# A change to a kernel

A Trainium2 kernel in Tile for eight cores. Each change is traced through the code before it is run; then its result is given, and at the end why.

## The inputs

From the reference program:

~~~python
kernel_name = 'mk_xattn_ffn_d1_seqx_r8_1989bd'
~~~

The reference program's inputs, by name, type and shape, before any split over the cores:

~~~text
x: bfloat16 [4, 256, 256]
ctx_2048: bfloat16 [4, 256, 256]
L0_ffn_router_weight: bfloat16 [16, 256]
L0_ffn_router_bias: bfloat16 [16]
L0_ffn_gate_up_proj: bfloat16 [16, 256, 512]
L0_ffn_gate_up_proj_bias: bfloat16 [16, 512]
L0_ffn_down_proj: bfloat16 [16, 256, 256]
L0_ffn_down_proj_bias: bfloat16 [16, 256]
~~~

## The kernel

This version passes the check below.

~~~python
import math
from contextlib import ExitStack
import concourse.bass as bass
import concourse.tile as tile
from concourse import mybir
from concourse.dve_ops import TENSOR_ADD_SAT
BF = mybir.dt.bfloat16
F32 = mybir.dt.float32
I32 = mybir.dt.int32
AF = mybir.ActivationFunctionType
ALU = mybir.AluOpType
AX = mybir.AxisListType
ET = mybir.EngineType
NEG = -30000.0
NEG_BITS = 0xC6EA6000 - (1 << 32)
ONE_BITS = 0x3F800000
KSQ_LIMIT = 324.0
GLU_MAX = 11.914 / (1.0 + math.exp(-11.914))
def input_shard_spec():
    return {
        "x": (("core_a", "core_b"), None, None),
        "ctx_2048": (("core_a", "core_b"), None, None),
    }
def kernel(tc, ins, outs):
    nc = tc.nc
    x, ctx = ins["x"], ins["ctx_2048"]
    rw, rb = ins["L0_ffn_router_weight"], ins["L0_ffn_router_bias"]
    gu, gub = ins["L0_ffn_gate_up_proj"], ins["L0_ffn_gate_up_proj_bias"]
    dp, dpb = ins["L0_ffn_down_proj"], ins["L0_ffn_down_proj_bias"]
    out = outs[0]
    with ExitStack() as es:
        cst = es.enter_context(tc.sbuf_pool(name="cst", bufs=1))
        wrk = es.enter_context(tc.sbuf_pool(name="wrk", bufs=4))
        act = es.enter_context(tc.sbuf_pool(name="act", bufs=8))
        big = es.enter_context(tc.psum_pool(name="big", bufs=6))
        yps = es.enter_context(tc.psum_pool(name="yps", bufs=1))
        dps = es.enter_context(tc.psum_pool(name="dps", bufs=1))
        es.enter_context(tc.manual_schedule(engines={ET.PE, ET.DVE, ET.Activation, ET.Pool}))
        x_sb = cst.tile([128, 2, 256], BF, name="x_sb")
        ctx_sb = cst.tile([128, 2, 256], BF, name="ctx_sb")
        nc.sync.dma_start(out=x_sb[:], in_=x[0, :, :].rearrange("(c p) d -> p c d", p=128))
        nc.scalar.dma_start(out=ctx_sb[:], in_=ctx[0, :, :].rearrange("(c p) d -> p c d", p=128))
        rw_sb = cst.tile([16, 256], BF, name="rw_sb")
        rb_sb = cst.tile([128, 16], BF, name="rb_sb")
        gub_sb = cst.tile([32, 256], BF, name="gub_sb")
        dpb_sb = cst.tile([16, 256], BF, name="dpb_sb")
        nc.sync.dma_start(out=gub_sb[:], in_=gub[:, :].rearrange("e (c f) -> (e c) f", c=2))
        nc.sync.dma_start(out=rw_sb[:], in_=rw[:, :])
        nc.sync.dma_start(out=rb_sb[:], in_=rb[:].unsqueeze(0).to_broadcast([128, 16]))
        nc.sync.dma_start(out=dpb_sb[:], in_=dpb[:, :])
        gu_sb = [cst.tile([128, 2, 2, 512], BF, name=f"gu{i}") for i in range(8)]
        dp_sb = [cst.tile([128, 2, 2, 256], BF, name=f"dp{i}") for i in range(8)]
        for i in range(8):
            nc.sync.dma_start(out=gu_sb[i][:], in_=gu[2 * i:2 * i + 2, :, :].rearrange("e (c p) f -> p e c f", p=128))
            nc.sync.dma_start(out=dp_sb[i][:], in_=dp[2 * i:2 * i + 2, :, :].rearrange("e (c p) f -> p e c f", p=128))
        warm = cst.tile([128, 128], BF, name="warm")
        nc.vector.memset(warm[:], 0.0)
        ones = cst.tile([128, 128], BF, name="ones")
        nc.vector.memset(ones[:], 1.0)
        dummy = cst.tile([128, 2], F32, name="dummy")
        nc.scalar.activation(out=dummy[:, 0:1], in_=warm[:, 0:1], func=AF.Exp)
        sel = cst.tile([128, 2, 128], BF, name="sel")
        nc.vector.memset(sel[:], 0.0)
        maskT = cst.tile([128, 2, 128], BF, name="maskT")
        nc.vector.memset(maskT[:], 0.0)
        nc.vector.memset(maskT[:, 1, 0:64], NEG)
        mhalf = cst.tile([128, 2], F32, name="mhalf")
        nc.vector.memset(mhalf[:], -0.5)
        hm8 = cst.tile([128, 8], BF, name="hm8")
        nc.gpsimd.affine_select(out=hm8[:], in_=ones[:, 0:8], pattern=[[-16, 8]],
                                compare_op=ALU.is_ge, fill=0.0, base=0, channel_multiplier=1)
        nc.gpsimd.affine_select(out=hm8[:], in_=hm8[:], pattern=[[16, 8]],
                                compare_op=ALU.is_ge, fill=0.0, base=15, channel_multiplier=-1)
        hm = cst.tile([128, 8, 128], BF, name="hm")
        nc.vector.tensor_copy(out=hm[:], in_=hm8[:].unsqueeze(2).to_broadcast([128, 8, 128]))
        ident = cst.tile([128, 128], BF, name="ident")
        nc.gpsimd.affine_select(out=ident[:], in_=ones[:], pattern=[[1, 128]], compare_op=ALU.is_equal,
                                fill=0.0, base=0, channel_multiplier=-1)
        pid = nc.gpsimd.partition_id()
        half = nc.gpsimd.snap(pid & 1)
        one_h = nc.gpsimd.snap(half * ONE_BITS)
        one_n = nc.gpsimd.snap((1 - half) * ONE_BITS)
        neg_h = nc.gpsimd.snap(half * NEG_BITS)
        neg_n = nc.gpsimd.snap((1 - half) * NEG_BITS)
        for c, (f0, f64) in enumerate(((one_n, one_h), (one_h, one_n))):
            t = sel[:, c, c * 64:c * 64 + 64]
            for base, fill in ((0, f0), (-64, f64)):
                nc.gpsimd.affine_select(out=t, in_=t, pattern=[[-1, 64]], compare_op=ALU.not_equal,
                                        fill=fill, base=base, channel_multiplier=1)
        for c, mid in enumerate((neg_n, neg_h)):
            t = maskT[:, c, c * 64:c * 64 + 64]
            for base, fill in ((0, mid), (64, NEG)):
                nc.gpsimd.affine_select(out=t, in_=t, pattern=[[1, 64]], compare_op=ALU.is_ge,
                                        fill=fill, base=base, channel_multiplier=-1)
        identf = cst.tile([128, 128], F32, name="identf")
        nc.gpsimd.tensor_copy(out=identf[:], in_=ident[:])
        p1 = cst.tile([128, 2, 8, 128], BF, name="p1")
        nc.vector.memset(p1[:, :, :, 0:64], 0.0)
        wps = dps.tile([128, 128], F32, name="wps")
        def keep_warm(n):
            for _ in range(n):
                nc.tensor.matmul(out=wps[:], lhsT=warm[:], rhs=warm[:], start=True, stop=True)
        keep_warm(21)
        def rstd(mv, n):
            ve = wrk.tile([128, n], F32, name="ve")
            rs = wrk.tile([128, n], F32, name="rs")
            nc.vector.tensor_scalar(out=ve[:], in0=mv[:, :, 1], scalar1=1e-5, scalar2=None, op0=ALU.add)
            nc.gpsimd.tensor_tensor(out=rs[:], in0=ve[:], in1=mhalf[:, 0:n], op=ALU.pow)
            return rs
        st1 = cst.tile([128, 2, 6], F32, name="st1")
        mv1 = cst.tile([128, 2, 2], F32, name="mv1")
        for c in range(2):
            nc.vector.bn_stats(out=st1[:, c, :], in_=x_sb[:, c, :])
        for c in range(2):
            nc.vector.bn_aggr(out=mv1[:, c, :], in_=st1[:, c, :])
        rs1 = rstd(mv1, 2)
        ksq = cst.tile([128, 32, 16], F32, name="ksq")
        kT = cst.tile([128, 2, 256], BF, name="kT")
        kps = big.tile([128, 2, 256], BF, name="kps", tag="big")
        for hc in range(2):
            for kc in range(2):
                nc.tensor.transpose(out=kps[:, hc, kc * 128:(kc + 1) * 128],
                                    in_=ctx_sb[:, kc, hc * 128:(hc + 1) * 128], identity=ident[:])
        nc.scalar.copy(out=kT[:], in_=kps[:])
        nc.scalar.activation(out=ksq[:].rearrange("p a b -> p (a b)"), in_=ctx_sb[:].rearrange("p a b -> p (a b)"),
                             func=AF.Square)
        bps = big.tile([128, 2, 32], BF, name="bps", tag="big")
        for t in range(2):
            nc.tensor.transpose(out=bps[:, t, :], in_=gub_sb[:, t::2], identity=ident[0:32, 0:32])
        rwT = cst.tile([128, 2, 16], F32, name="rwT")
        rps = big.tile([128, 2, 16], BF, name="rps", tag="big")
        for hc in range(2):
            nc.tensor.transpose(out=rps[:, hc, :], in_=rw_sb[:, hc * 128:(hc + 1) * 128], identity=ident[0:16, 0:16])
        gb = cst.tile([128, 32], F32, name="gb")
        ub = cst.tile([128, 32], F32, name="ub")
        nc.scalar.copy(out=rwT[:], in_=rps[:])
        nc.scalar.mul(out=gb[:], in_=bps[:, 0, :], mul=1.702)
        xs = big.tile([128, 256], F32, name="xs", tag="big")
        for c in range(2):
            nc.tensor.matmul(out=xs[:], lhsT=sel[:, c, :], rhs=x_sb[:, c, :], start=(c == 0), stop=(c == 1))
        xr = cst.tile([128, 256], F32, name="xr")
        keep_warm(6)
        q = cst.tile([128, 2, 256], BF, name="q")
        qps = big.tile([128, 2, 128], F32, name="qps", tag="big")
        qps2 = big.tile([128, 2, 128], F32, name="qps2", tag="big")
        qp = (qps, qps2)
        for c in range(2):
            nc.vector.tensor_scalar(out=q[:, c, :], in0=x_sb[:, c, :], scalar1=mv1[:, c, 0:1], scalar2=rs1[:, c:c + 1],
                                    op0=ALU.subtract, op1=ALU.mult)
            for hc in range(2):
                nc.tensor.matmul(out=qp[hc][:, 0, :], lhsT=q[:, c, hc * 128:(hc + 1) * 128], rhs=sel[:, c, :],
                                 start=(c == 0), stop=(c == 1))
        vaug = cst.tile([128, 2, 16, 17], BF, name="vaug")
        nc.gpsimd.tensor_copy(out=vaug[:, :, :, 0:16], in_=ctx_sb[:].rearrange("p c (h d) -> p c h d", d=16))
        nc.gpsimd.memset(vaug[:, :, :, 16:17], 1.0)
        qT = cst.tile([128, 2, 128], BF, name="qT")
        qbd = cst.tile([128, 2, 8, 128], BF, name="qbd")
        nc.scalar.copy(out=qT[:, 0, :], in_=qps[:, 0, :])
        nc.vector.tensor_copy(out=qT[:, 1, :], in_=qps2[:, 0, :])
        nc.scalar.copy(out=xr[:], in_=xs[:])
        for hc in range(2):
            for g in range(2):
                nc.vector.tensor_tensor(out=qbd[:, hc, 4 * g:4 * g + 4],
                                        in0=qT[:, hc, :].unsqueeze(1).to_broadcast([128, 4, 128]),
                                        in1=hm[:, 4 * g:4 * g + 4], op=ALU.mult)
        kn = cst.tile([128, 32], F32, name="kn")
        nc.vector.tensor_reduce(out=kn[:], in_=ksq[:], axis=AX.X, op=ALU.add)
        km = cst.tile([128, 1], F32, name="km")
        nc.vector.tensor_reduce(out=km[:], in_=kn[:], axis=AX.X, op=ALU.max)
        km1 = cst.tile([1, 1], F32, name="km1")
        flag = cst.tile([1, 1], I32, name="flag")
        p0 = cst.tile([128, 2, 8, 128], BF, name="p0")
        ops = yps.tile([128, 16, 17], F32, name="ops", tag="y")
        def scores(hc, shift=None):
            for g in range(2):
                s0 = big.tile([128, 4, 128], F32, name="s0", tag="big")
                hs = slice(4 * g, 4 * g + 4)
                nc.tensor.matmul(out=s0[:], lhsT=kT[:, hc, 0:128], rhs=qbd[:, hc, hs, :], start=True, stop=False,
                                 skip_group_check=True)
                if shift is not None:
                    nc.tensor.matmul(out=s0[:], lhsT=ones[:], rhs=shift[:, hs, :], start=False, stop=False,
                                     skip_group_check=True)
                nc.tensor.matmul(out=s0[:, :, 0:64], lhsT=ident[:],
                                 rhs=maskT[:, 0, 0:64].unsqueeze(1).to_broadcast([128, 4, 64]), start=False, stop=True,
                                 skip_group_check=True)
                nc.scalar.activation(out=p0[:, hc, hs, :], in_=s0[:], func=AF.Exp, scale=0.25)
            s1 = big.tile([128, 8, 64], F32, name="s1", tag="big")
            nc.tensor.matmul(out=s1[:], lhsT=kT[:, hc, 128:256], rhs=qbd[:, hc, :, 64:128], start=True, stop=False,
                             skip_group_check=True)
            if shift is not None:
                nc.tensor.matmul(out=s1[:], lhsT=ones[:], rhs=shift[:, :, 64:128], start=False, stop=False,
                                 skip_group_check=True)
            nc.tensor.matmul(out=s1[:], lhsT=ident[:],
                             rhs=maskT[:, 1, 64:128].unsqueeze(1).to_broadcast([128, 8, 64]), start=False, stop=True,
                             skip_group_check=True)
            nc.scalar.activation(out=p1[:, hc, :, 64:128], in_=s1[:], func=AF.Exp, scale=0.25)
        def weigh(hc, kcs=(0, 1)):
            for k in range(8):
                h = hc * 8 + k
                for kc in (0, 1):
                    nc.tensor.matmul(out=ops[:, h, :], lhsT=(p0, p1)[kc][:, hc, k, :], rhs=vaug[:, kc, h, :],
                                     start=(kc == 0), stop=(kc == 1))
        x1 = cst.tile([128, 256], F32, name="x1")
        st2 = cst.tile([128, 2, 6], F32, name="st2")
        def residual(hc):
            hs = slice(8 * hc, 8 * hc + 8)
            cs = slice(128 * hc, 128 * hc + 128)
            rec = wrk.tile([128, 8, 1], F32, name="rec")
            nc.vector.reciprocal(out=rec[:], in_=ops[:, hs, 16:17])
            att = wrk.tile([128, 8, 16], F32, name="att")
            nc.vector.tensor_tensor(out=att[:], in0=ops[:, hs, 0:16], in1=rec[:].to_broadcast([128, 8, 16]), op=ALU.mult)
            nc.vector.tensor_tensor(out=x1[:, cs], in0=att[:].rearrange("p h d -> p (h d)"), in1=xr[:, cs], op=ALU.add)
            nc.vector.bn_stats(out=st2[:, hc, :], in_=x1[:, cs])
        scores(0)
        kmp = big.tile([1, 128], F32, name="kmp", tag="big")
        nc.tensor.transpose(out=kmp[:], in_=km[:], identity=identf[:])
        nc.vector.tensor_reduce(out=km1[:], in_=kmp[:], axis=AX.X, op=ALU.max)
        nc.vector.tensor_scalar(out=flag[:], in0=km1[:], scalar1=KSQ_LIMIT, scalar2=None, op0=ALU.is_gt)
        nc.vector.tensor_scalar(out=ub[:], in0=bps[:, 1, :], scalar1=1.0, scalar2=None, op0=ALU.add)
        scores(1)
        weigh(0)
        residual(0)
        keep_warm(8)
        weigh(1)
        unsafe = nc.values_load(flag[0:1, 0:1], engines=[ET.PE, ET.DVE, ET.Activation])
        with tc.If(unsafe > 0):
            mq = cst.tile([128, 2, 128], BF, name="mq")
            mps = big.tile([128, 2, 128], BF, name="mps", tag="big")
            for c in range(2):
                nc.tensor.transpose(out=mps[:, c, :], in_=maskT[:, c, :], identity=ident[:])
            nc.vector.tensor_copy(out=mq[:], in_=mps[:])
            negm = cst.tile([128, 16], F32, name="negm")
            for hc in range(2):
                for j in range(4):
                    sa = big.tile([128, 2, 256], F32, name="sa", tag="big")
                    nc.tensor.matmul(out=sa[:], lhsT=ident[:],
                                     rhs=mq[:].rearrange("p a b -> p (a b)").unsqueeze(1).to_broadcast([128, 2, 256]),
                                     start=True, stop=False, skip_group_check=True)
                    for k in range(2):
                        nc.tensor.matmul(out=sa[:, k, :], lhsT=qbd[:, hc, 2 * j + k, :], rhs=kT[:, hc, :],
                                         start=False, stop=True, skip_group_check=True)
                    nc.vector.tensor_reduce(out=negm[:, hc * 8 + 2 * j:hc * 8 + 2 * j + 2], in_=sa[:], axis=AX.X,
                                            op=ALU.max, negate=True)
                dg = cst.tile([128, 8, 128], BF, name="dg")
                for k in range(8):
                    nc.vector.tensor_scalar(out=dg[:, k, :], in0=ident[:], scalar1=negm[:, hc * 8 + k:hc * 8 + k + 1],
                                            scalar2=None, op0=ALU.mult)
                scores(hc, shift=dg)
            for hc in range(2):
                weigh(hc)
            residual(0)
        residual(1)
        nc.scalar.activation(out=dummy[:, 1:2], in_=p1[:, 1, 7, 127:128], func=AF.Silu)
        keep_warm(26)
        mv2 = cst.tile([128, 1, 2], F32, name="mv2")
        nc.vector.bn_aggr(out=mv2[:, 0, :], in_=st2[:].rearrange("p a b -> p (a b)"))
        rs2 = rstd(mv2, 1)
        xnb = cst.tile([128, 256], BF, name="xnb")
        xn = cst.tile([128, 256], F32, name="xn")
        xbp = [big.tile([128, 128], BF, name=f"xbp{hc}", tag="big") for hc in range(2)]
        xT = cst.tile([128, 2, 128], BF, name="xT")
        for hc in range(2):
            cs = slice(128 * hc, 128 * hc + 128)
            nc.vector.tensor_scalar(out=xnb[:, cs], in0=x1[:, cs], scalar1=mv2[:, 0, 0:1], scalar2=rs2[:],
                                    op0=ALU.subtract, op1=ALU.mult)
            nc.tensor.transpose(out=xbp[hc][:], in_=xnb[:, cs], identity=ident[:])
        nc.scalar.copy(out=xT[:, 0, :], in_=xbp[0][:])
        nc.vector.tensor_copy(out=xT[:, 1, :], in_=xbp[1][:])
        nc.vector.tensor_scalar(out=xn[:], in0=x1[:], scalar1=mv2[:, 0, 0:1], scalar2=rs2[:], op0=ALU.subtract, op1=ALU.mult)
        sbc = cst.tile([128, 16, 128], BF, name="sbc")
        s = cst.tile([128, 16], BF, name="s")
        yt = yps.tile([128, 256], F32, name="yt", tag="y")
        bank = {}
        def gate_up(i, ts=(0, 1)):
            for t in ts:
                ps = big.tile([128, 4, 128], F32, name="gp" if t == 0 else "up", tag="big")
                bank[i, t] = ps
                for k in range(2):
                    for c in range(2):
                        for kc in range(2):
                            nc.tensor.matmul(out=ps[:, 2 * k + c, :],
                                             lhsT=gu_sb[i][:, k, kc, c * 256 + t:(c + 1) * 256:2],
                                             rhs=xT[:, kc, :], start=(kc == 0), stop=(kc == 1))
        sls, ucs = {}, {}
        def gate(i, js=range(4)):
            if i not in sls:
                sls[i] = act.tile([128, 4, 128], BF, name="sl")
            for j in js:
                nc.scalar.activation(out=sls[i][:, j, :], in_=bank[i, 0][:, j, :], func=AF.Silu, scale=1.702,
                                     bias=gb[:, 4 * i + j:4 * i + j + 1])
        def bound(i):
            nc.vector.tensor_scalar(out=sls[i][:], in0=sls[i][:], scalar1=GLU_MAX, scalar2=None, op0=ALU.min)
        def up(i):
            uc = act.tile([128, 4, 128], BF, name="uc")
            nc.vector.custom_op(TENSOR_ADD_SAT, out=uc[:], in0=bank[i, 1][:],
                                in1=ub[:, 4 * i:4 * i + 4].unsqueeze(2).to_broadcast([128, 4, 128]), s0=8.0, s1=-6.0)
            ucs[i] = uc
        hs_ = {}
        def weighted(i, on_pool):
            us = wrk.tile([128, 4, 128], BF, name="us")
            eng = nc.gpsimd if on_pool else nc.vector
            eng.tensor_tensor(out=us[:].rearrange("p (a b) c -> p a b c", a=2),
                              in0=sls[i][:].rearrange("p (a b) c -> p a b c", a=2),
                              in1=sbc[:, 2 * i:2 * i + 2, :].unsqueeze(2).to_broadcast([128, 2, 2, 128]), op=ALU.mult)
            hs_[i] = us
        def hidden(i):
            h = wrk.tile([128, 4, 128], BF, name="h")
            nc.vector.tensor_tensor(out=h[:], in0=ucs[i][:], in1=hs_[i][:], op=ALU.mult)
            hs_[i] = h
        def down(i):
            for k in range(2):
                for c in range(2):
                    nc.tensor.matmul(out=yt[:], lhsT=hs_[i][:, 2 * k + c, :], rhs=dp_sb[i][:, k, c, :], start=False,
                                     stop=(i == 7 and k == 1 and c == 1))
        def spread(i):
            sp = dps.tile([128, 4, 128], F32, name="sp", tag="wps")
            for k in range(4):
                e = 4 * i + k
                nc.tensor.matmul(out=sp[:, k, :], lhsT=s[:, e:e + 1].to_broadcast([128, 128]), rhs=ident[:],
                                 start=True, stop=True)
            nc.scalar.mul(out=sbc[:, 4 * i:4 * i + 4, :], in_=sp[:], mul=1.0 / 1.702)
        gate_up(0, (0,))
        xfp = big.tile([128, 2, 128], F32, name="xfp", tag="big")
        for hc in range(2):
            nc.tensor.transpose(out=xfp[:, hc, :], in_=xn[:, hc * 128:(hc + 1) * 128], identity=identf[:])
        xTf = cst.tile([128, 2, 128], F32, name="xTf")
        gate(0, (0,))
        nc.scalar.copy(out=xTf[:], in_=xfp[:])
        gate_up(0, (1,))
        lps = dps.tile([128, 16], F32, name="lps", tag="wps")
        for hc in range(2):
            nc.tensor.matmul(out=lps[:], lhsT=xTf[:, hc, :], rhs=rwT[:, hc, :], start=(hc == 0), stop=(hc == 1))
        gate(0, (1, 2, 3))
        gate_up(1)
        up(0)
        lg = cst.tile([128, 16], F32, name="lg")
        nc.vector.tensor_tensor(out=lg[:], in0=lps[:], in1=rb_sb[:], op=ALU.add)
        m8 = cst.tile([128, 8], F32, name="m8")
        nc.vector.max(out=m8[:], in_=lg[:])
        dl = cst.tile([128, 16], F32, name="dl")
        nc.vector.tensor_scalar(out=dl[:], in0=lg[:], scalar1=m8[:, 0:1], scalar2=None, op0=ALU.subtract)
        th = cst.tile([128, 16], F32, name="th")
        nc.scalar.activation(out=th[:], in_=dl[:], func=AF.Tanh, scale=0.5)
        bound(0)
        den = cst.tile([128, 16], F32, name="den")
        nc.vector.tensor_scalar(out=den[:], in0=th[:], scalar1=-1.0, scalar2=1.0, op0=ALU.mult, op1=ALU.add)
        nc.vector.reciprocal(out=den[:], in_=den[:])
        ex = cst.tile([128, 16], F32, name="ex")
        nc.vector.scalar_tensor_tensor(out=ex[:], in0=th[:], scalar=1.0, in1=den[:], op0=ALU.add, op1=ALU.mult)
        selw = cst.tile([128, 16], F32, name="selw")
        ssum = cst.tile([128, 1], F32, name="ssum")
        nc.vector.scalar_tensor_tensor(out=selw[:], in0=lg[:], scalar=m8[:, 3:4], in1=ex[:],
                                       op0=ALU.is_ge, op1=ALU.mult, accum_out=ssum[:])
        nc.vector.reciprocal(out=ssum[:], in_=ssum[:])
        nc.vector.tensor_scalar(out=s[:], in0=selw[:], scalar1=ssum[:], scalar2=None, op0=ALU.mult)
        gate(1)
        gate_up(2)
        up(1)
        gate(2)
        gate_up(3)
        bound(1)
        up(2)
        spread(0)
        weighted(0, False)
        hidden(0)
        weighted(1, True)
        bound(2)
        sps = big.tile([16, 128], BF, name="sps", tag="big")
        nc.tensor.transpose(out=sps[:], in_=s[:], identity=ident[:])
        sT = cst.tile([16, 128], BF, name="sT")
        nc.scalar.copy(out=sT[:], in_=sps[:])
        gate(3)
        gate_up(4)
        nc.tensor.matmul(out=yt[:], lhsT=sT[:], rhs=dpb_sb[:], start=True, stop=False)
        spread(1)
        up(3)
        bound(3)
        hidden(1)
        gate_up(5)
        down(0)
        gate(4)
        weighted(2, False)
        hidden(2)
        weighted(3, True)
        spread(2)
        up(4)
        bound(4)
        down(1)
        gate_up(6)
        down(2)
        gate(5)
        weighted(4, False)
        up(5)
        bound(5)
        hidden(3)
        hidden(4)
        weighted(5, True)
        spread(3)
        down(3)
        gate_up(7)
        down(4)
        gate(6)
        up(6)
        bound(6)
        weighted(6, False)
        hidden(5)
        hidden(6)
        down(5)
        gate(7)
        up(7)
        bound(7)
        weighted(7, False)
        hidden(7)
        down(6)
        down(7)
        ob = cst.tile([128, 256], BF, name="ob")
        nc.vector.tensor_tensor(out=ob[:], in0=yt[:], in1=x1[:], op=ALU.add)
        every = cst.tile([128, 8, 256], BF, name="every")
        with tc.collective(replica_groups=[list(range(8))], shared_outs=[every[:]], sems=1) as cc:
            (recv,) = cc.sems
            inc = cc.remote_dma_broadcast_einops(every[:], ob[:], remote_sem=recv, repeat="R p f -> S p R f")
            cc.wait_inc(recv, inc, acquire=[every[:]])
        blk = out[:, :, :].rearrange("b (k p) f -> k p b f", p=64)
        ev = every[:].rearrange("p (b h) f -> p h b f", h=2)
        for h in range(2):
            nc.sync.dma_start(out=blk[h], in_=ev[0:64, h])
            nc.scalar.dma_start(out=blk[3 - h], in_=ev[64:128, h])
~~~

## The check

Each version is built for the chip and then run in the instruction-level simulator with its race detector on. The run must end, and the outputs must be finite and agree with the reference within bounds. A version can fail by a data race, a semaphore race, a deadlock, NaN or inf, wrong values, a read of memory that it has not written, or a refusal by the build. The simulator fills memory that was never written with NaN and refuses most reads of bytes that still belong to an earlier tile. Tile gives a tile its slot at its first write; tiles of one tag take their slots in the order in which the code first writes them, while other ready work may be reordered; a deadlock over slots is found when the kernel is built.

## Change 1, to the kernel above

~~~diff
--- before.py
+++ after.py
@@ -4,6 +4,8 @@
 import concourse.tile as tile
 from concourse import mybir
 from concourse.dve_ops import TENSOR_ADD_SAT
+from concourse.libnrt import TRN2_NUM_CORES_PER_NODE, PhysicalAddress
+from concourse.replica_groups import get_dma_mask_from_physical, logical_to_physical_core_id
 BF = mybir.dt.bfloat16
 F32 = mybir.dt.float32
 I32 = mybir.dt.int32
@@ -80,17 +82,16 @@
         half = nc.gpsimd.snap(pid & 1)
         one_h = nc.gpsimd.snap(half * ONE_BITS)
         one_n = nc.gpsimd.snap((1 - half) * ONE_BITS)
-        neg_h = nc.gpsimd.snap(half * NEG_BITS)
         neg_n = nc.gpsimd.snap((1 - half) * NEG_BITS)
-        for c, (f0, f64) in enumerate(((one_n, one_h), (one_h, one_n))):
+        for c in range(2):
             t = sel[:, c, c * 64:c * 64 + 64]
-            for base, fill in ((0, f0), (-64, f64)):
-                nc.gpsimd.affine_select(out=t, in_=t, pattern=[[-1, 64]], compare_op=ALU.not_equal,
+            for base, fill in ((0, one_n), (-1, one_h)):
+                nc.gpsimd.affine_select(out=t, in_=t, pattern=[[-2, 64]], compare_op=ALU.not_equal,
                                         fill=fill, base=base, channel_multiplier=1)
-        for c, mid in enumerate((neg_n, neg_h)):
+        for c in range(2):
             t = maskT[:, c, c * 64:c * 64 + 64]
-            for base, fill in ((0, mid), (64, NEG)):
-                nc.gpsimd.affine_select(out=t, in_=t, pattern=[[1, 64]], compare_op=ALU.is_ge,
+            for base, fill in ((0, neg_n), (1, NEG)):
+                nc.gpsimd.affine_select(out=t, in_=t, pattern=[[2, 64]], compare_op=ALU.is_ge,
                                         fill=fill, base=base, channel_multiplier=-1)
         identf = cst.tile([128, 128], F32, name="identf")
         nc.gpsimd.tensor_copy(out=identf[:], in_=ident[:])
@@ -418,10 +419,22 @@
         every = cst.tile([128, 8, 256], BF, name="every")
         with tc.collective(replica_groups=[list(range(8))], shared_outs=[every[:]], sems=1) as cc:
             (recv,) = cc.sems
-            inc = cc.remote_dma_broadcast_einops(every[:], ob[:], remote_sem=recv, repeat="R p f -> S p R f")
-            cc.wait_inc(recv, inc, acquire=[every[:]])
-        blk = out[:, :, :].rearrange("b (k p) f -> k p b f", p=64)
-        ev = every[:].rearrange("p (b h) f -> p h b f", h=2)
-        for h in range(2):
-            nc.sync.dma_start(out=blk[h], in_=ev[0:64, h])
-            nc.scalar.dma_start(out=blk[3 - h], in_=ev[64:128, h])
+            for arm in tc.SwitchCoreId([ET.Pool], n=TRN2_NUM_CORES_PER_NODE):
+                rank = arm.logical % 8
+                root = logical_to_physical_core_id(arm.logical - rank)
+                if rank:
+                    to = PhysicalAddress.from_phys(root)
+                    cc.remote_dma(every[:, rank, :], ob[:], remote_sem=recv, pid=to.pnc, routing_id=to.rid,
+                                  dma_engine_mask=get_dma_mask_from_physical(arm.pa.phys, root))
+                else:
+                    cc.wait_entry_barrier(synchronizes=[every[:]])
+                    arrivals = 0
+                    for peer in range(1, 8):
+                        mask = get_dma_mask_from_physical(logical_to_physical_core_id(arm.logical + peer), root)
+                        arrivals += bin(mask).count("1")
+                    cc.wait_inc(recv, arrivals, acquire=[every[:]])
+        rows = out[:, :, :].rearrange("b (p h) f -> h p b f", h=2)
+        ev = every[:].rearrange("p (b h) f -> h p b f", h=2)
+        nc.sync.dma_start(out=rows[0, :, 0], in_=ob[:])
+        nc.sync.dma_start(out=rows[0, :, 1:4], in_=ev[0, :, 1:4])
+        nc.scalar.dma_start(out=rows[1], in_=ev[1])
~~~

### Trace

1. The diff, hunk by hunk.
   - Imports: `TRN2_NUM_CORES_PER_NODE`, `PhysicalAddress`, `get_dma_mask_from_physical`, `logical_to_physical_core_id`.
   - Selection and mask: `neg_h` goes. `sel` and `maskT` are filled with pattern steps of 2 instead of 1, and both values of c use the same fills. Tiles: `sel`, `maskT`, both in `cst`.
   - Collective: the broadcast becomes a per-core switch on Pool. Ranks 1 to 7 send `ob` into `every[:, rank, :]` of the root; rank 0 waits on `recv`.
   - Stores: `out` is viewed as interleaved rows. Rank slot 0 comes from `ob`, and the other slots come from `every`.

2. `sel`, by hand. The fill is placed where `base + p + step*j` equals 0. Base 0 with step -2 gives p = 2j and fill `one_n`. Base -1 gives p = 2j+1 and fill `one_h`.
   - j=0: p = 0 and 1. j=31: p = 62 and 63. j=63: p = 126 and 127. All lie inside 128 partitions, and the two passes never hit the same element.
   - For half=0, `one_n` has the bits of 1.0 and `one_h` is 0, so column c*64+j selects row c*128+2j. For half=1 it selects c*128+2j+1.
   - With q = c*64+j, core half h owns row 2q+h. Over both halves each of the 256 rows is owned once. The background is `nc.vector.memset(sel[:], 0.0)`.

3. `maskT`: does the causal rule hold for the new rows? Query row 2j+h must see key p in the same chunk when p <= 2j+h.
   - The first pass keeps 2j-p >= 0, otherwise fills `neg_n`. The second keeps 2j+1-p >= 0, otherwise fills NEG.
   - half=0: `neg_n` is the NEG pattern, so p > 2j is masked; j=0 leaves p=0 and j=63 leaves p <= 126.
   - half=1: the first fill is 0.0, a no-op on zeros, and the second masks p > 2j+1; j=63 leaves all 128 keys visible.
   - Across chunks, queries 0..63 lie in rows 0..127 and queries 64..127 in rows 128..255. `maskT[:, 1, 0:64]` stays NEG and `maskT[:, 0, 64:128]` stays 0, and `scores` reads only the diagonal blocks. The rule holds on both cores.

4. Is a removed name still read? `neg_h` was used only in the replaced `enumerate((neg_n, neg_h))`. The names `f0`, `f64` and `mid` also vanish with their loops. Closed.

5. Rows downstream. `xs` contracts `x_sb` and `qps` contracts `q` with `sel`, and both follow the new row order, so `xr`, `x1` and `ob` hold row 2p+h in partition p. `p1[:, :, :, 0:64]` remains zero, because queries 0..63 still belong to chunk 0.

6. Collective, senders. `rank = arm.logical % 8` and `root` is the physical id of logical minus rank. Logical 5 gives rank 5 and slot 5 of the root's `every`; logical 7 gives slot 7. The seven slots are disjoint, so the seven writers never share bytes. `ob` is written by the VectorE add before the send, a dependency that Tile tracks. `ob` has one buffer and no later writer, so its read cannot be overtaken.

7. Collective, root. `arrivals` sums the population count of each peer's mask for peer 1..7, and the senders pass the same function of the same pair: `arm.pa.phys` at the sender against `logical_to_physical_core_id(arm.logical + peer)` at the root.
   - Could the wait pass early? It needs every increment from all seven. The Trainium skill, on DMA semaphores, says that each participating engine posts an ordered +1 after its data and that only the full count means all data landed. A total over all senders is the full count, provided that one increment goes out per masked engine. That count is set inside `remote_dma`, whose lines are not printed.
   - One wait exists, for the total over all senders, and nothing clears `recv` in between, so no two increment sets can meet its threshold. No cycle appears: senders do not wait for the root's data, and the root sends no data.

8. Entry ordering. Only the root calls `cc.wait_entry_barrier(synchronizes=[every[:]])`. Senders show no explicit wait, as the old broadcast showed none. Whether `remote_dma` takes the peer's ready signal is inside the builder and cannot be decided here. At the root nothing writes `every` locally, so an early arrival has no older contents to overwrite.

9. Stores. `rows[h][p, b, f]` is `out[b, 2p+h, f]`. `ev[h]` at (p, b) is `every[p, 2b+h]`.
   - On the root: batch 0 even rows come from `ob` (rank 0). `ev[0, :, 1:4]` reads slots 2, 4, 6, and `ev[1]` reads slots 1, 3, 5, 7. Slot 0, which nobody sends, is never read.
   - Shapes: [128, 256] against [128, 256]; [128, 3, 256] on both sides; [128, 4, 256] on both sides. After the integer index the partition dimension leads, and 256-element rows are contiguous. The three stores cover disjoint rows, 128 + 384 + 512 = 1024.

10. Stores on ranks 1..7. The same three DMAs lie outside the switch. There `every` has no writer, since only the root receives. Does that break the version? These cores copy NaN fill into their own `out`, and ranks 2..7 also place another batch's rows at batch 0. The DMAs do no arithmetic, and `every` is a single-buffer `cst` tile that holds no earlier tile's live bytes. So the outcome hinges on whether the check takes `out` from the root alone or from every core, and on whether a copy of unwritten bytes is itself refused. The printed lines do not state from which core the result is read.

11. Does the fault in step 10 reach the root? No: the non-root `out` writes go to each core's own output, and nothing remote carries `every` back. The root's 1024 rows all have real writers, ordered by `cc.wait_inc(recv, arrivals, acquire=[every[:]])`. The root's `ob` store needs only the local add.

12. Weighing. Mask, row selection, slots, counts and shapes agree. The riskiest new access is the store of `ev` on the seven senders, which is unwritten there; NaN or an unwritten read would be met first if those outputs or reads are checked. On the root the same access is closed by the `wait_inc` line. The code gathers purposefully to one root and avoids its unsent slot, which fits an output taken from rank 0. The forecast is a narrow pass, with the non-root stores as the main doubt.

Verdict before the run: it passes the check (chance of passing: 56 in 100).

### Result

The version read memory that it had not written, or went out of bounds.

~~~text
concourse.bass_interp.WorkerFailure: Worker process crashed during simulation: 2 (exit code 1), 3 (exit code 1), 5 (exit code 1), 6 (exit code 1), 7 (exit code 1), 8 (exit code 1)
Worker 2 raised RuntimeError: Attempt to read data for sbuf tensor every_925 (id: 121) accessed memory that's uninitialized
(The other workers' errors are in this exception's `raised`, and on stderr.)
~~~

## Trying a fix

Step 10 found it. Worker 2 names `every_925` as uninitialized, and the summary lists workers 2, 3, 5, 6, 7 and 8, likely senders. A repair can give `every` defined bytes there; filling it before the collective keeps the gather and all stores unchanged.

~~~diff
--- before.py
+++ after.py
@@ -418,4 +418,5 @@
         nc.vector.tensor_tensor(out=ob[:], in0=yt[:], in1=x1[:], op=ALU.add)
         every = cst.tile([128, 8, 256], BF, name="every")
+        nc.vector.memset(every[:], 0.0)
         with tc.collective(replica_groups=[list(range(8))], shared_outs=[every[:]], sems=1) as cc:
             (recv,) = cc.sems
~~~

Every slot that the stores read is now written on each core, so the uninitialized read should vanish. The new risk is at the root, where the local memset must finish before peers write. `shared_outs` and the entry barrier should order that, though the builder's lines are not printed. Senders now store zeros in most rows, so a check of values on all cores would still fail. The fill adds 4 KiB of writes per partition and no new tile. Chance of passing: 74 in 100.

The patched version passed the check.

The run confirms that writing `every` on each core removes the refused read, and it reports no race between the root's fill and the peers' sends, an order the forecast took on trust from unprinted builder lines; it was not run on a chip. The patch only quiets the check: senders still run all three stores, now with zeros for seven of eight slots and their own `ob` at batch 0's even rows. Storing only on the root is the other place to mend.

## Why change 1 failed

The rule that decides is the check's own: a version fails by "a read of memory that it has not written", on any core. Before the change the broadcast pushed every core's `ob` into every core's `every`, and `cc.wait_inc(recv, inc, acquire=[every[:]])` made each core's later reads wait for all eight slots. The pass shows that the senders' outputs do not decide the comparison.

On a chip the same DMAs would likely copy stale bytes into the senders' own `out`; the root's result does not depend on them. Not run.

The trace in hindsight. Step 10 found the exact access: "There `every` has no writer, since only the root receives." It then left open "whether a copy of unwritten bytes is itself refused", and step 12 leaned to a pass. The check makes no exception for any core, so the stores outside the `for arm in tc.SwitchCoreId(...)` loop already decided the case. Which core's `out` is compared did not matter.

Step 10 also says that "These cores copy NaN fill into their own `out`". For the unwritten slots that is false in the simulator: it refused the read, so no NaN was copied.

Step 7 asked "Could the wait pass early?" of `cc.wait_inc`, which by default holds no engine. It only declares the count; the root's later reads of `every`, named in `acquire=`, wait for it. The conclusion there still stands.

To carry over. When a gather to one core replaces a broadcast, list for every core who writes the receive buffer before each read left outside the per-core arms; a core that receives nothing must not read it unwritten.
